# Graph network: three SAGE layers, attention, four rk steps, relational layer

A Trainium2 kernel in raw Bass, and a series of changes to it. Each change is traced through the code, then its result is given.

DVE marks each edge's node block in `member_bf`, PE counts and ranks the edges by matmul in PSUM, and GpSimd scatters the records into lists of 880 tiles of 128, one by destination ("F") and one by source ("R"). Thirteen sums over these lists follow: rows are gathered by tile ("gat F" loads them four tiles at a time), DVE builds a one-hot per tile by comparing list word 2 with the column numbers, PE multiplies into `half_of` (banks 0 to 2 or 3 to 5) over windows of eight tiles, and ACT stores each window in SBUF. During "gat F", PE also turns the one-hots in bank 7 and fetches per-node attention terms into bank 6. Dense steps, a peak pass and the relation products use the PSUM banks between the sums. Counting semaphores order the engines, and `st` waits on `step` between dependent DVE instructions.

## The inputs

The reference program's inputs, by name, type and shape:

~~~text
x: float32 [6250, 128]
src: int32 [106250]
dst: int32 [106250]
edge_attr3_4x1: float32 [106250, 4, 1]
edge_type_64: int32 [106250]
edge_weight1: float32 [106250, 1]
L0_gnn_W_self0: float32 [128, 128]
L0_gnn_W_neigh0: float32 [128, 128]
L0_gnn_b0: float32 [128]
L0_gnn_W_self1: float32 [128, 128]
L0_gnn_W_neigh1: float32 [128, 128]
L0_gnn_b1: float32 [128]
L0_gnn_W_self2: float32 [128, 128]
L0_gnn_W_neigh2: float32 [128, 128]
L0_gnn_b2: float32 [128]
L1_gnn_coeffs_t: float32 [3]
L1_gnn_lin_weight: float32 [3, 128, 128]
L1_gnn_lin_bias: float32 [3, 128]
L1_gnn_att_src: float32 [3, 1, 4, 32]
L1_gnn_att_dst: float32 [3, 1, 4, 32]
L3_gnn_weight: float32 [16, 128, 128]
L3_gnn_w_comp: float32 [64, 16]
L3_gnn_h_bias: float32 [128]
L3_gnn_loop_weight: float32 [128, 128]
~~~

## The kernel

This version passes the check below. Parts that the changes do not touch are left out, as marked.

~~~python
from contextlib import ExitStack
import concourse.bass as bass
from concourse import mybir
F32 = mybir.dt.float32
BF16 = mybir.dt.bfloat16
I32 = mybir.dt.int32
ALU = mybir.AluOpType
ACT = mybir.ActivationFunctionType
AX = mybir.AxisListType.X
P = 128
NODES = 6250
FEAT = 128
HEADS = 4
HC = FEAT // HEADS
EDGES = 106250
RELS = 64
BASES = 16
COEFS = 3
BLOCKS = -(-NODES // P)
LAST = NODES - (BLOCKS - 1) * P
ROWS = BLOCKS * P
EP = P
EC = -(-EDGES // EP)
CT = 10
CU = 6
CHUNKS = -(-EC // (CT * CU)) * CU
CI = CHUNKS // CU
CB = CT * BLOCKS
EW = CHUNKS * CT
SU = 10
SI = -(-EC // SU)
SPARE = EP * EC - EDGES
LIVE = EC - SPARE
PART_RUNS = [(0, 112), (112, P - 1)]
UNROLL = 16
HALF = UNROLL // 2
MAX_TILES = (EDGES + BLOCKS * P) // P
TILES = -(-MAX_TILES // UNROLL) * UNROLL
ITERS = TILES // UNROLL
RING = 4
W = 8
AUX = FEAT + HEADS
GB = 7
GI = BLOCKS // GB
BIG = float(2.0 ** 100)
TINY = float(2.0 ** -126)
LN_EPS = 1e-5
SLOPE = 0.2
assert 0 <= SPARE < EC and CI * CU * CT == EW and EC <= EW and GB * GI == BLOCKS
assert TILES % 8 == 0 and TILES // 8 <= P and CB <= 512
SUMS = ["sage0 F", "sage1 F", "sage2 F", "gat F",
        "rk0 F", "rk0 R", "rk1 F", "rk1 R", "rk2 F", "rk2 R", "rk3 F", "rk3 R", "rel F"]
SCALED = SUMS[3:]
ROWS_NAMED = ["sage0 F", "rk0 F", "rk0 R", "rel F"]
QUAD = 4
QUADS = TILES // QUAD
QRING = 4
WINDOW = 8
WINDOWS = TILES // WINDOW
SLOTS = 9
SLOT_BANKS = 3
PAD_BLOCKS = 44
assert TILES % PAD_BLOCKS == 0 and PAD_BLOCKS < BLOCKS
SUM_WORDS = (BLOCKS + SLOTS - 1) * AUX
WHOLE = [(0, BLOCKS)]
SEVENTHS = [(n * GB, (n + 1) * GB) for n in range(GI)]
THIRDS = [(0, 17), (17, 33), (33, BLOCKS)]
TABLES = {"sage0": WHOLE, "sage1": SEVENTHS, "sage2": SEVENTHS, "gat": SEVENTHS, "peak": WHOLE,
          "rk0": WHOLE, "rk1": THIRDS, "rk2": THIRDS, "rk3": THIRDS}
PAUSES = {"sage0 F": 5, "sage1 F": 4, "sage2 F": 14, "peak F": SI - 23}
def gnn_kernel(nc, x, src, dst, edge_attr, edge_type, edge_weight, W_self0, W_neigh0, b0, W_self1,
               W_neigh1, b1, W_self2, W_neigh2, b2, coeffs, lin_weight, lin_bias, att_src, att_dst,
               rel_weight, w_comp, h_bias, loop_weight, out):
    with ExitStack() as ctx:
        def sb(name, shape, dt=F32):
            return ctx.enter_context(nc.sbuf_tensor(name, shape, dt))
        def sem(name):
            return ctx.enter_context(nc.semaphore(name))
        def dram(name, shape, dt=F32):
            return nc.dram_tensor(name, shape, dt, kind="Internal").ap()
# ... lines 81 to 89 left out
        X = sb("X", [P, BLOCKS, FEAT])
        H = sb("H", [P, BLOCKS, FEAT])
        work = sb("work", [P, 2 * SUM_WORDS])
        K = work[:, 0:BLOCKS * FEAT].rearrange("p (b f) -> p b f", f=FEAT)
        sums_flat = {"R": work[:, 0:SUM_WORDS], "F": work[:, SUM_WORDS:]}
        SUM_OF = {key: flat.rearrange("p (b f) -> p b f", f=AUX)[:, 0:BLOCKS, :] for key, flat in sums_flat.items()}
        ACC, ACC_R = SUM_OF["F"], SUM_OF["R"]
# ... lines 97 to 119 left out
        PEAK = sb("PEAK", [P, BLOCKS, HEADS])
        ADM = sb("ADM", [P, BLOCKS, 2 * HEADS])
        REC = sb("REC", [P, BLOCKS, HEADS])
# ... lines 123 to 139 left out
        PARTS = 3
        NV = PARTS * 2 * HEADS
# ... lines 142 to 145 left out
        ADM_PARTS = hflat[:, at:at + BLOCKS * NV // 2].bitcast(BF16).rearrange("p (b k h) -> p b k h", b=BLOCKS, k=PARTS)
# ... lines 147 to 152 left out
        W_REL = work[:, 0:RELS * FEAT]
        W_MIX = work[:, 2048:2048 + RELS * FEAT]
        K_LAST = work[:, 8704:8704 + BLOCKS * FEAT].rearrange("p (b f) -> p b f", f=FEAT)
        SQ = 4 * 512
        stage = lists["R"][:, :, :].rearrange("p t w -> p (t w)")[:, 0:3 * SQ].rearrange("p (s n) -> p s n", s=3)
        bases_sb = work[0:BASES, 2048 + RELS * FEAT:2048 + RELS * FEAT + 4096].rearrange("b (i o) -> b i o", o=32)
        def place(at, n, dt=F32, p=EP):
            v = work[0:p, at:at + n]
            return v if dt == F32 else v.bitcast(dt)
# ... lines 162 to 171 left out
        earlier, ones, zeros = (work[:, at:at + n // 2].bitcast(BF16) for at, n in ((EW * 15, P), (EW * 15 + 64, P), (EW * 15 + 128, 512)))
        key_n = place(3200, CU * CT, I32)
        key_q = place(3200 + CU * CT, CU * CT, I32)
        to_row = {"F": place(0, EW, I32), "R": rows_of_list["R"][0:EP, 0:EW]}
        member_bf = work[0:EP, 850:850 + CU * CB // 2].bitcast(BF16).rearrange("p (s n) -> p s n", s=CU)
        rank_t = work[0:EP, 2330:2330 + CB]
        carry = work[:, 2830:2830 + BLOCKS]
        small = work[:, 2880:2880 + 5 * BLOCKS].rearrange("p (k b) -> p k b", k=5)
        small_i = work[:, 3150:3150 + BLOCKS].bitcast(I32)
        tile_no_i = work[:, 11060:11068].bitcast(I32)
        tile_no = work[:, 11068:11076]
        tile_blk = work[:, 11076:11084]
        tile_blk_i = work[:, 11084:11092].bitcast(I32)
        tile_slot = work[:, 11092:11100]
        tile_bank = work[:, 11500:11516].rearrange("p (k j) -> p k j", k=2)
        tile_slot_i = work[:, 11516:11524].bitcast(I32)
        tile_cmp = work[:, 11100:11100 + 8 * BLOCKS].rearrange("p (t b) -> p t b", b=BLOCKS)
        ps = ctx.enter_context(nc.psum_tensor("ps", [P, 8, 512], F32))
        half_of = [ps[:, SLOT_BANKS * n:SLOT_BANKS * (n + 1), :] for n in range(2)]
        raw_blank = sem("raw_blank")
        spare_ready = sem("spare_ready")
        raw_loaded = sem("raw_loaded")
        weights_loaded = sem("weights_loaded")
        x_loaded = sem("x_loaded")
        iotas = sem("iotas")
        consts = sem("consts")
        pads_ready = sem("pads_ready")
        pads_written = sem("pads_written")
# ... lines 200 to 260 left out
        def quads_before(name):
            return QUADS * SUMS.index(name)
        def windows_before(name):
            return WINDOWS * SUMS.index(name)
        def quad_of_rows(q):
            return rows[:, q % QRING * QUAD:(q % QRING + 1) * QUAD, :].rearrange("p t f -> p (t f)")
        def quad_there(name, q):
            return 16 * (1 if name == "gat F" else QUAD) * (q // QRING + 1)
        def table_at(eng, name):
            eng.wait_ge(table_written, 16 * parts_through(name))
        def parts_through(name):
            names = list(TABLES)
            return sum(len(TABLES[other]) for other in names[:names.index(name) + 1])
        def blocks_of_tiles(engine, t):
            _, values = nc.values_load_multi_w_load_instructions(
                block_of[0:1, t:t + UNROLL], engines=(engine,), min_val=0, max_val=BLOCKS - 1,
                skip_runtime_bounds_check_because="each is a count of BLOCKS - 1 comparisons")
            return values
        def blocks_of_body(engine, i):
            _, values = nc.values_load_multi_w_load_instructions(
                block_of[0:1, bass.ds(i * UNROLL, UNROLL)], engines=(engine,), min_val=0, max_val=BLOCKS - 1,
                skip_runtime_bounds_check_because="each is a count of BLOCKS - 1 comparisons")
            return values
        def firsts_of(engine, key, w, n):
            _, values = nc.values_load_multi_w_load_instructions(
                slot_of[key][0:1, w * WINDOW:(w + n) * WINDOW].rearrange("o (w j) -> o w j", j=WINDOW)[:, :, 0], engines=(engine,),
                min_val=0, max_val=(BLOCKS - 1) * AUX,
                skip_runtime_bounds_check_because="each is AUX times a count of BLOCKS - 1 comparisons")
            return values
        def slots_of(engine, key, w):
            _, values = nc.values_load_multi_w_load_instructions(
                slot_of[key][0:1, w * WINDOW + 1:(w + 1) * WINDOW], engines=(engine,),
                min_val=0, max_val=2 * 512 + AUX,
                skip_runtime_bounds_check_because="each block has a tile, so that eight tiles in a row are of eight blocks in a row at most")
            return values
        block = ctx.enter_context(nc.Block())
        @block.sync
        def _(sp):
# ... lines 299 to 311 left out
            for k, key in enumerate("FR"):
                sp.wait_ge(blocks_ready, k + 1)
                sp.dma_start(slot_dram[key].rearrange("(p j) -> p j", j=8), tile_slot_i[0:TILES // 8, :]).then_inc(blocks_written, 16)
                if key == "F":
                    sp.dma_start(block_dram.rearrange("(p j) -> p j", j=8), tile_blk_i[0:TILES // 8, :]).then_inc(blocks_written, 16)
                sp.wait_ge(blocks_written, 32 if key == "F" else 48)
                sp.dma_start(slot_of[key][:, :], slot_dram[key].rearrange("(o t) -> o t", o=1)).then_inc(blocks_loaded, 16)
            def load_list(k, key):
                for q in range(SU):
                    sp.wait_ge(scattered[q], 16 * len(range(q, EC, SU)) * (k + 1))
                sp.dma_start(lists[key][:, :, :].rearrange("p t w -> p (t w)"),
                             list_dram[key][0:P * TILES, :].rearrange("(p t) w -> p (t w)", p=P)).then_inc(list_loaded, 16)
            n = 0
            for name, parts in TABLES.items():
# ... lines 326 to 337 left out
                if name == "peak":
# ... lines 339 to 342 left out
                    for q in range(QUADS):
                        if q < QRING:
                            sp.wait_ge(spilled[q], 16 * (QUADS // QRING))
                        else:
                            sp.wait_ge(quad_summed, quads_before("gat F") + q - QRING + 1)
                        sp.dma_start(quad_of_rows(q), gat_rows[q]).then_inc(quad_landed["gat F"][q % QRING], 16)
                if name == "sage0":
                    for q in range(4):
# ... lines 351 to 379 left out
        def _(pool):
            nc.gpsimd.iota(iota_i[:, :], pattern=[[1, P]], base=0, channel_multiplier=0).then_inc(iotas, 1)
            nc.gpsimd.iota(part_i[:, :], pattern=[[0, 1]], base=0, channel_multiplier=1).then_inc(iotas, 1)
            nc.gpsimd.iota(tile_no_i, pattern=[[1, 8]], base=0, channel_multiplier=8).then_inc(iotas, 1)
            nc.gpsimd.iota(rows_of_list["F"][:, :], pattern=[[0, TILES // PAD_BLOCKS], [P, PAD_BLOCKS]], base=0, channel_multiplier=1).then_inc(iotas, 1)
            nc.gpsimd.iota(spare_i, pattern=[[1, SPARE]], base=LIVE, channel_multiplier=EC).then_inc(iotas, 1)
            def scatter(key, c):
                pool.indirect_dma_start(out=list_dram[key], out_offset=bass.IndirectOffsetOnAxis(ap=to_row[key][:, c:c + 1], axis=0),
                                        in_=lists[key][0:EP, c, :], in_offset=None).then_inc(scattered[c % SU], 16)
            pool.wait_ge(pads_written, 32)
            for c in range(EC):
                if c % (CU * CT) == 0:
                    pool.wait_ge(records_ready, c // (CU * CT) + 1)
                if c == LIVE:
                    pool.wait_ge(spare_ready, 1)
                scatter("F", c)
            def gathers(name, from_table):
                key, n0 = name[-1], quads_before(name)
                for q in range(QUADS):
                    if n0 + q >= QRING:
                        pool.wait_ge(quad_summed, n0 + q - QRING + 1)
                    for s in range(QUAD):
                        t = q * QUAD + s
                        pool.indirect_dma_start(out=rows[:, t % UNROLL, 0:FEAT], out_offset=None, in_=from_table,
                                                in_offset=bass.IndirectOffsetOnAxis(ap=rows_of_list[key][:, t:t + 1], axis=0)
                                                ).then_inc(quad_landed[name][q % QRING], 16)
# ... lines 406 to 438 left out
        def _(act):
# ... lines 440 to 450 left out
            def store_window(key, w, m0, firsts):
                act.wait_ge(window_summed, m0 + w + 1)
                nc.scalar.copy(sums_flat[key][:, bass.ds(firsts[w % 10], SLOTS * AUX)].rearrange("p (k f) -> p k f", k=SLOT_BANKS),
                               half_of[w % 2][:, :, 0:SLOTS * AUX // SLOT_BANKS]).then_inc(window_stored, 1)
            def store_windows(name):
                key, m0 = name[-1], windows_before(name)
                for w in range(WINDOWS):
                    if w % 10 == 0:
                        firsts = firsts_of(mybir.EngineType.Activation, key, w, 10)
                    store_window(key, w, m0, firsts)
            def root_of(k):
                act.wait_ge(variance, k + 1)
                nc.scalar.sqrt(stat[:, 2, :], stat[:, 1, :]).then_inc(root, 1)
            def peak_pass():
                for q in range(QUADS):
                    act.wait_ge(alphas_moved, q + 1)
                    if q >= 2:
                        act.wait_ge(peak_summed, q - 1)
                    for t in range(q * QUAD, (q + 1) * QUAD):
                        for h in range(HEADS - 1):
                            ins = nc.scalar.mul(diag[:, t % (2 * QUAD), h, :], ident[:, :], share[:, t, h:h + 1])
                        ins.then_inc(diag_ready, 1)
            def share_and_sums():
                m0 = windows_before("gat F")
                for i in range(ITERS + 2):
                    for g in range(UNROLL // RING):
                        if i < ITERS:
                            act.wait_ge(rows_turned, i * (UNROLL // RING) + g + 3)
                            nc.scalar.copy(member4[:, g % 2, :, :].rearrange("p t e -> p (t e)"), ps[:, 7, :]).then_inc(turned_copied, 1)
                        if g == 0 and 1 <= i <= ITERS:
                            act.wait_ge(shares_raw, i)
# ... lines 482 to 512 left out
            for g in range(GI):
                act.wait_ge(dense_turned, GI * 4 + g + 1)
                nc.scalar.copy(H[:, g * GB:(g + 1) * GB, :].rearrange("p g f -> p (g f)"),
                               ps[:, g % 4 * 2:g % 4 * 2 + 2, :].rearrange("p k f -> p (k f)")[:, 0:GB * P]).then_inc(dense_copied, 1)
            store_windows("rel F")
        class Steps:
            def __init__(self, dve):
                self.dve, self.n, self.reg, self.per = dve, 0, None, 0
            def __call__(self, ins, wait=True):
                self.n += 1
                ins.then_inc(step, 1)
                if wait:
                    self.dve.wait_ge(step, self.n if self.reg is None else self.reg * self.per + (self.n - self.skipped))
            def enter(self, reg, per, start=0):
                self.reg, self.per, self.n0, self.skipped = reg, per, self.n, per * start
            def leave(self, trips):
                assert self.n - self.n0 == self.per, (self.n - self.n0, self.per)
                self.n = self.n0 + self.per * trips
                self.reg = None
        @block.vector
        def _(dve):
            v = nc.vector
            def move(into, of):
                return v.tensor_scalar(into, of, 1.0, None, ALU.mult)
            st = Steps(dve)
            dve.sem_inc(chunk_ranked, 2)
            dve.sem_inc(fetch_read, 1)
            for view, n, at in ((src_i, 1, ROWS), (dst_i, 1, ROWS), (type_i, 1, 0), (norm_f, 1, 0.0), (attr_f, HEADS, 0.0)):
                v.memset(view[:, LIVE * n:], at).then_inc(raw_blank, 1)
            dve.wait_ge(iotas, 5)
            st(v.tensor_copy(iota[:, :], iota_i[:, :]), False)
            st(v.tensor_copy(iota_bf[:, :], iota_i[:, :]), False)
            st(v.tensor_copy(part[:, :], part_i[:, :]), False)
            st(v.tensor_copy(tile_no, tile_no_i))
            v.tensor_scalar(ident[:, :], iota[:, :], part[:, 0:1], None, ALU.is_equal).then_inc(consts, 1)
            v.tensor_scalar(earlier[:, :], iota[:, :], part[:, 0:1], None, ALU.is_gt).then_inc(consts, 1)
            v.memset(ones[:, :], 1.0).then_inc(consts, 1)
            v.memset(zeros[:, :], 0.0).then_inc(consts, 1)
            v.memset(naught[:, :], 0.0).then_inc(consts, 1)
            st(v.tensor_scalar(valid[:, :], part[:, :], float(LAST), None, ALU.is_lt), False)
            st(v.memset(X[:, BLOCKS - 1, :], 0.0), False)
            for key in "FR":
                st(v.memset(lists[key][:, :, :], 0.0))
                st(v.tensor_copy(lists[key][:, :, 0], rows_of_list["F"][:, :]), False)
                if key == "F":
                    st(v.tensor_scalar(lists[key][:, :, 1], rows_of_list["F"][:, :], float(RELS), None, ALU.mult), False)
                v.memset(lists[key][:, :, 2], -1.0).then_inc(pads_ready, 1)
            st(v.tensor_scalar(spare_i, spare_i, float(EDGES - 1), 0.0, ALU.subtract, ALU.max))
            st(v.tensor_scalar(tile_spare, spare_i, 1.0, float(P * TILES - 1), ALU.min, ALU.mult))
            st(v.tensor_tensor(spare_i, spare_i, tile_spare, ALU.add), False)
            dve.wait_ge(raw_loaded, 16 * 15)
            def blocks_of_nodes(key, near):
                st(v.tensor_scalar(key_t, near, 7, None, ALU.arith_shift_right))
                st(v.tensor_copy(hi_f[key], key_t))
            def records():
                st(v.tensor_tensor(self_f, src_i, dst_i, ALU.is_equal))
                for key, near, far in (("F", dst_i, src_i), ("R", src_i, dst_i)):
                    rec = lists[key][0:EP, 0:EW, :]
                    if key == "R":
                        blocks_of_nodes(key, near)
# ... lines 573 to 576 left out
                    st(v.tensor_tensor(rec[:, :, 0], pos_all, far, ALU.add))
                    st(v.tensor_copy(rec[:, :, 3:3 + HEADS], attr_f.rearrange("p (c h) -> p c h", h=HEADS)))
                rec = lists["F"][0:EP, 0:EW, :]
                st(v.scalar_tensor_tensor(out=rec[:, :, 1], in0=src_i, scalar=float(RELS), in1=type_i, op0=ALU.mult, op1=ALU.add))
                st(v.tensor_copy(rec[:, :, 7], norm_f))
            def members(key, i, t, m0):
                dve.wait_ge(chunk_summed, i * CU + (m0 + t + 1))
                hi = hi_f[key][:, bass.ds(i * CU * CT + t * CT, CT)].unsqueeze(2).to_broadcast([EP, CT, BLOCKS])
                v.tensor_tensor(member_bf[:, t, :].rearrange("p (c b) -> p c b", b=BLOCKS), hi,
                                iota[0:EP, 0:BLOCKS].unsqueeze(1).to_broadcast([EP, CT, BLOCKS]),
                                ALU.is_equal).then_inc(chunk_members, 1)
            blocks_of_nodes("F", dst_i)
            for k, key in enumerate("FR"):
                m0 = 2 * k * CHUNKS
                with dve.Fori(0, CI) as i:
                    for t in range(CU):
                        members(key, i, t, m0)
                if k == 0:
                    dve.wait_ge(pads_written, 32)
                    records()
                dve.wait_ge(counts_closed, k + 1)
                st(v.tensor_reduce(small[:, 0, :], ps[:, 6, 0:CB].rearrange("p (c b) -> p b c", b=BLOCKS), AX, ALU.add))
                st(v.tensor_scalar(small_i, small[:, 0, :], float(P - 1), None, ALU.add))
                st(v.tensor_scalar(small_i, small_i, 7, None, ALU.arith_shift_right))
# ... lines 601 to 615 left out
                first = tile_blk[:, 0:1]
                st(v.tensor_copy(tile_blk_i, tile_blk), False)
                st(v.tensor_scalar(tile_slot, tile_blk, first, None, ALU.subtract))
                st(v.tensor_scalar(tile_bank[:, 0, :], tile_slot, 3.0, float(512 - 3 * AUX), ALU.is_ge, ALU.mult), False)
                st(v.tensor_scalar(tile_bank[:, 1, :], tile_slot, 6.0, float(512 - 3 * AUX), ALU.is_ge, ALU.mult))
                st(v.scalar_tensor_tensor(out=tile_slot, in0=tile_slot, scalar=float(AUX), in1=tile_bank[:, 0, :], op0=ALU.mult, op1=ALU.add))
                st(v.tensor_tensor(tile_slot, tile_slot, tile_bank[:, 1, :], ALU.add))
                st(v.tensor_scalar(tile_slot[:, 0:1], first, float(AUX), None, ALU.mult))
                v.tensor_copy(tile_slot_i, tile_slot).then_inc(blocks_ready, 1)
                m0 += CHUNKS
                with dve.Fori(0, CI) as i:
                    st.enter(i, 3 * CU + 3)
                    for t in range(CU):
                        members(key, i, t, m0)
                    for t in range(CU):
                        dve.wait_ge(chunk_summed, i * CU + (m0 + t + 1 + CU))
                        rank3 = rank_t.rearrange("p (c b) -> p c b", b=BLOCKS)
                        st(v.tensor_tensor(rank3, ps[0:EP, t % 3, 0:CB].rearrange("p (c b) -> p c b", b=BLOCKS),
                                           carry[0:EP, :].unsqueeze(1).to_broadcast([EP, CT, BLOCKS]), ALU.add))
                        st(v.tensor_tensor(rank_t, rank_t, member_bf[:, t, :], ALU.mult))
                        st(v.tensor_reduce(pos_f[:, t * CT:(t + 1) * CT], rank3, AX, ALU.add), False)
                        v.tensor_tensor(carry, carry, ps[:, 3 + t % 3, 0:BLOCKS], ALU.add).then_inc(chunk_ranked, 1)
                        dve.wait_ge(chunk_ranked, i * CU + (k * CHUNKS + t + 1 + 2))
                    st(v.tensor_copy(key_n, pos_f))
                    st(v.tensor_scalar(key_q, key_n, 7, None, ALU.arith_shift_right))
                    st(v.tensor_scalar(key_n, key_n, P - 1, None, ALU.bitwise_and))
                    v.scalar_tensor_tensor(out=to_row[key][:, bass.ds(i * CU * CT, CU * CT)], in0=key_n, scalar=float(TILES),
                                           in1=key_q, op0=ALU.mult, op1=ALU.add).then_inc(records_ready, 1)
                    st.leave(CI)
# ... lines 645 to 660 left out
            def name_rows(key, word):
                if word == 1:
                    v.tensor_copy(rows_of_list[key][:, :], lists[key][:, :, 1]).then_inc(rows_named, 1)
                else:
                    v.tensor_copy(rows_of_list[key][:, :], lists[key][:, :, 0]).then_inc(rows_named, 1)
            def wide(a):
                return a.unsqueeze(2).to_broadcast([P, BLOCKS, FEAT])
            def heads(a):
                return a.rearrange("p b (h c) -> p (b h) c", c=HC)
            def over_heads(a):
                return a.rearrange("p b h -> p (b h)").unsqueeze(2).to_broadcast([P, BLOCKS * HEADS, HC])
            def norm_relu(k, K=K, parts=()):
# ... lines 673 to 679 left out
                st(v.reciprocal(stat[:, 3, :], stat[:, 2, :]))
                for lo, hi in parts:
                    v.scalar_tensor_tensor(out=H[:, lo:hi, :], in0=H[:, lo:hi, :], scalar=0.0,
                                           in1=stat[:, 3, lo:hi].unsqueeze(2).to_broadcast([P, hi - lo, FEAT]), op0=ALU.max, op1=ALU.mult).then_inc(dense_in, 1)
                if parts:
                    return None
                return v.scalar_tensor_tensor(out=H[:, :, :], in0=H[:, :, :], scalar=0.0, in1=wide(stat[:, 3, :]), op0=ALU.max, op1=ALU.mult)
            def members_of_window(name, w):
                m0, L = windows_before(name), lists[name[-1]]
                if m0 + w >= 2:
                    dve.wait_ge(window_stored, m0 + w - 1)
                for q in (2 * w, 2 * w + 1):
                    slots = slice(q % QRING * QUAD, (q % QRING + 1) * QUAD)
                    v.tensor_tensor(onehot[:, slots, :], iota[:, :].unsqueeze(1).to_broadcast([P, QUAD, P]),
                                    L[:, q * QUAD:(q + 1) * QUAD, 2].unsqueeze(2).to_broadcast([P, QUAD, P]),
                                    ALU.is_equal).then_inc(quad_members, 1)
            def scale_quad(name, q, weights, aux):
                slots, tiles = slice(q % QRING * QUAD, (q % QRING + 1) * QUAD), slice(q * QUAD, (q + 1) * QUAD)
                dve.wait_ge(quad_landed[name][q % QRING], quad_there(name, q))
                if aux is not None:
                    st(move(rows[:, slots, FEAT:AUX], aux[:, tiles, :]), False)
                at = rows[:, slots, 0:FEAT]
                if weights is None:
                    v.tensor_tensor(at, at, lists[name[-1]][:, tiles, 7].unsqueeze(2).to_broadcast([P, QUAD, FEAT]), ALU.mult).then_inc(quad_scaled, 1)
                else:
                    at = at.rearrange("p t (h c) -> p t h c", c=HC)
                    v.tensor_tensor(at, at, weights[:, tiles, :].unsqueeze(3).to_broadcast([P, QUAD, HEADS, HC]), ALU.mult).then_inc(quad_scaled, 1)
            def sums_begin(name):
                v.memset(SUM_OF[name[-1]][:, 0, :], 0.0).then_inc(sums_clear, 1)
                members_of_window(name, 0)
            def sums_end(name):
                dve.wait_ge(window_stored, windows_before(name) + WINDOWS)
            def block_sums(name, weights=None, aux=None):
                sums_begin(name)
                for w in range(WINDOWS):
                    if name in SCALED:
                        scale_quad(name, 2 * w, weights, aux)
                    if w + 1 < WINDOWS:
                        members_of_window(name, w + 1)
                    if name in SCALED:
                        scale_quad(name, 2 * w + 1, weights, aux)
                sums_end(name)
            def dense(k):
                pair, c = k < 3, GI * k
                def mean_of(g):
                    blocks = slice(g * GB, (g + 1) * GB)
                    if g >= 2:
                        dve.wait_ge(dense_turned, c + g - 1)
                    v.tensor_tensor(means[g % 2][:, :, :], ACC[:, blocks, 0:FEAT],
                                    rdeg[:, blocks].unsqueeze(2).to_broadcast([P, GB, FEAT]), ALU.mult).then_inc(dense_in, 1)
                if pair:
                    mean_of(0)
# ... lines 732 to 752 left out
            for g in range(FEAT // 8):
                dve.wait_ge(rel_mixed, g + 1)
                v.tensor_copy(W_MIX.rearrange("p (r o) -> p o r", o=FEAT)[:, g * 8:(g + 1) * 8, :],
                              ps[:, 6 + g % 2, :].rearrange("p (o r) -> p o r", r=RELS)).then_inc(rel_copied, 1)
            dve.wait_ge(list_loaded, 16)
            st(v.tensor_copy(rows_of_list["F"][:, :], lists["F"][:, :, 1]))
            v.tensor_scalar(rows_of_list["F"][:, :], rows_of_list["F"][:, :], 6, None, ALU.arith_shift_right).then_inc(rows_named, 1)
            st(v.memset(rows[:, :, FEAT:], 1.0), False)
            dve.wait_ge(rel_kept, 16)
            for k in range(3):
                block_sums(f"sage{k} F")
                if k == 0:
                    st(v.tensor_scalar(rdeg[:, :], ACC[:, :, FEAT], 1.0, None, ALU.max))
                    st(v.reciprocal(rdeg[:, :], rdeg[:, :]))
                table_at(dve, f"sage{k}")
                dense(k)
            st(v.tensor_tensor(X[:, :, :], X[:, :, :], H[:, :, :], ALU.add))
            st(norm_relu(1))
            dense(3)
            for vec, into in ((a_src, PEAK[:, :, :]), (a_dst, ADM[:, :, 0:HEADS])):
                st(v.tensor_tensor(K, H[:, :, :], vec[:, :].unsqueeze(1).to_broadcast([P, BLOCKS, FEAT]), ALU.mult))
                st(v.tensor_reduce(into, K.rearrange("p b (h c) -> p b h c", c=HC), AX, ALU.add))
            v.memset(peak_tile[:, 0, 1:2], 0.0).then_inc(table_ready, 1)
# ... lines 776 to 779 left out
            def peak_largest(q, j, blk):
                dve.wait_ge(peak_read, q + 1)
                if q or j:
                    dve.wait_ge(peak_added, q * QUAD + j)
                at = ADM[:, bass.ds(blk, 1), HEADS:].rearrange("p b h -> p (b h)")
                v.tensor_tensor(at, at, peak4[:, q % 2, j * HEADS:(j + 1) * HEADS], ALU.max).then_inc(peak_added, 1)
            def peak_operands(q, between):
# ... lines 787 to 790 left out
                move(share[:, tiles, :], rows[:, q % QRING * QUAD:(q % QRING + 1) * QUAD, FEAT:AUX]).then_inc(alphas_moved, 1)
                v.tensor_tensor(onehot[:, slots, :], numbers, node, ALU.is_equal).then_inc(peak_members, 1)
                between(0)
                v.tensor_tensor(absent[:, slots, :], numbers, node, ALU.not_equal).then_inc(peak_members, 1)
                between(1)
                dve.wait_ge(alphas_moved, q + 1)
                v.tensor_tensor(diag[:, slots, HEADS - 1, :], ident[:, :].unsqueeze(1).to_broadcast([P, QUAD, P]),
                                share[:, tiles, HEADS - 1].unsqueeze(2).to_broadcast([P, QUAD, P]), ALU.mult).then_inc(peak_members, 1)
                between(2)
            def peaks_of(q):
                dve.wait_ge(peak_summed, q + 1)
                v.tensor_reduce(peak4[:, q % 2, :], ps[:, q % 2 * QUAD:(q % 2 + 1) * QUAD, :].rearrange("p k (h e) -> p (k h) e", h=HEADS),
                                AX, ALU.max).then_inc(peak_read, 1)
# ... lines 804 to 806 left out
                def between(j):
                    if q >= 2:
                        peak_largest(q - 2, j, blk[(q - 2) % QRING * QUAD + j])
# ... lines 810 to 813 left out
            for q in (QUADS - 2, QUADS - 1):
                for j in range(QUAD):
                    peak_largest(q, j, blk[q % QRING * QUAD + j])
                if q == QUADS - 2:
                    peaks_of(QUADS - 1)
            dve.wait_ge(peak_added, TILES)
            table_at(dve, "peak")
            st(v.tensor_tensor(PEAK[:, :, :], ADM[:, :, HEADS:], ADM[:, :, 0:HEADS], ALU.add))
            st(v.scalar_tensor_tensor(out=ADM[:, :, HEADS:], in0=PEAK[:, :, :], scalar=SLOPE, in1=PEAK[:, :, :], op0=ALU.mult, op1=ALU.max))
            st(v.tensor_copy(ident_bf, ident[:, :]), False)
            st(v.tensor_copy(ADM_PARTS[:, :, 0, :], ADM[:, :, :]))
            st(v.tensor_tensor(adm_rest, ADM[:, :, :], ADM_PARTS[:, :, 0, :], ALU.subtract))
            st(v.tensor_copy(ADM_PARTS[:, :, 1, :], adm_rest))
            st(v.tensor_tensor(adm_rest, adm_rest, ADM_PARTS[:, :, 1, :], ALU.subtract))
            st(v.tensor_copy(ADM_PARTS[:, :, 2, :], adm_rest))
            def members_of(i, g):
                dve.wait_ge(rows_turned, i * (UNROLL // RING) + g + 1)
                v.tensor_tensor(onehot4[:, g % 2, :, :], iota[:, :].unsqueeze(1).to_broadcast([P, RING, P]),
                                lists["F"][:, i * UNROLL + g * RING:i * UNROLL + (g + 1) * RING, 2].unsqueeze(2).to_broadcast([P, RING, P]),
                                ALU.is_equal).then_inc(share_members, 1)
            def exponents(i):
                dve.wait_ge(fetched, i + 1)
                v.tensor_copy(parts16.rearrange("p t k h -> p (t k h)"), ps[:, 6, 0:UNROLL * NV]).then_inc(fetch_read, 1)
                dve.wait_ge(fetch_read, i + 2)
                st(v.tensor_tensor(adm16, parts16[:, :, 2, :], parts16[:, :, 1, :], ALU.add))
                st(v.tensor_tensor(adm16, adm16, parts16[:, :, 0, :], ALU.add))
                dve.wait_ge(shares_exp, i + 1)
                st(v.tensor_tensor(alpha16[:, 0, :, :], share[:, i * UNROLL:(i + 1) * UNROLL, :], adm16[:, :, 0:HEADS], ALU.add))
                st(v.scalar_tensor_tensor(out=alpha16[:, 1, :, :], in0=alpha16[:, 0, :, :], scalar=SLOPE, in1=alpha16[:, 0, :, :], op0=ALU.mult, op1=ALU.max))
                st(v.tensor_tensor(alpha16[:, 1, :, :], alpha16[:, 1, :, :], adm16[:, :, HEADS:], ALU.subtract))
                v.tensor_scalar(alpha16[:, 1, :, :], alpha16[:, 1, :, :], 0.0, None, ALU.min).then_inc(shares_raw, 1)
            for i in range(ITERS + 2):
                k = i - 2
                if k == 0:
                    sums_begin("gat F")
                if k >= 0:
                    dve.wait_ge(shares_exp, k + 2)
                for g in range(UNROLL // RING):
                    if i < ITERS:
                        members_of(i, g)
                    if k >= 0:
                        scale_quad("gat F", k * (UNROLL // QUAD) + g, share, share)
                    if g == 0 and 1 <= i <= ITERS:
                        exponents(i - 1)
                    if k >= 0 and g % 2 == 0 and 2 * k + g // 2 + 1 < WINDOWS:
                        members_of_window("gat F", 2 * k + g // 2 + 1)
            sums_end("gat F")
            st(v.tensor_scalar(REC[:, :, :], ACC[:, :, FEAT:AUX], 1e-16, None, ALU.add))
            st(v.reciprocal(REC[:, :, :], REC[:, :, :]))
            st(v.tensor_copy(H[:, :, :], ACC[:, :, 0:FEAT]))
            st(v.tensor_tensor(heads(H[:, :, :]), heads(H[:, :, :]), over_heads(REC[:, :, :]), ALU.mult))
            st(v.tensor_tensor(X[:, :, :], X[:, :, :], H[:, :, :], ALU.add))
            name_rows("F", 0)
            st(norm_relu(2))
            v.tensor_scalar(H[:, BLOCKS - 1, :], H[:, BLOCKS - 1, :], valid[:, 0:1], None, ALU.mult).then_inc(table_ready, 1)
            dve.wait_ge(table_ready, parts_through("rk0"))
            st(v.tensor_tensor(X[:, :, :], X[:, :, :], H[:, :, :], ALU.add))
            for k in range(4):
                if k:
                    table_at(dve, f"rk{k}")
                for key in "FR":
                    if k == 0 and key == "R":
                        dve.wait_ge(list_loaded, 32)
                        name_rows("R", 0)
                    attr = lists[key][:, :, 3:3 + HEADS]
                    block_sums(f"rk{k} {key}", weights=attr, aux=attr if k == 0 else None)
                n = AUX if k == 0 else FEAT
                for lo, hi in THIRDS:
                    A, count = ACC[:, lo:hi, 0:FEAT], hi - lo
# ... lines 883 to 900 left out
            for u in range(4):
                dve.wait_ge(rel_product, u + 1)
                if u == 3:
                    dve.wait_ge(rel_written[0], 16)
                v.tensor_copy(stage[:, u % 3, :], ps[:, 4 * (u % 2):4 * (u % 2) + 4, :].rearrange("p k f -> p (k f)")).then_inc(rel_staged, 1)
            def three_blocks(i, last):
                for n in range(12):
                    dve.wait_ge(rel_product, i * 12 + (5 + n))
                    dve.wait_ge(rel_written[(n + 1) % 3], i * 64 + 16 * ((4 + n) // 3))
                    v.tensor_copy(stage[:, (n + 1) % 3, :], ps[:, 4 * (n % 2):4 * (n % 2) + 4, :].rearrange("p k f -> p (k f)")).then_inc(rel_staged, 1)
                    if n % 4 == 3 and not last:
                        move(held[:, n // 4, :], H[:, bass.ds(i * 3 + (4 + n // 4), 1), :].rearrange("p b f -> p (b f)")).then_inc(block_held, 1)
            with dve.Fori(0, (BLOCKS - 1) // 3 - 1) as i:
                three_blocks(i, False)
            three_blocks((BLOCKS - 1) // 3 - 1, True)
            dve.wait_ge(rel_staged, 4 * BLOCKS)
            for g in range(GI):
                dve.wait_ge(dense_out, GI * 4 + g + 1)
                bank = g % 4 * 2
                v.tensor_tensor(H[:, g * GB:(g + 1) * GB, :], ps[:, bank:bank + 2, :].rearrange("p k f -> p (k f)")[:, 0:GB * P].rearrange("p (g f) -> p g f", f=FEAT),
                                bias[:, 4, :].unsqueeze(1).to_broadcast([P, GB, FEAT]), ALU.add).then_inc(loop_added, 1)
            dve.wait_ge(loop_added, GI)
            block_sums("rel F")
            for lo, hi in THIRDS:
                A, xv = ACC[:, lo:hi, 0:FEAT], X[:, lo:hi, :]
                st(v.tensor_tensor(A, A, H[:, lo:hi, :], ALU.add))
                v.scalar_tensor_tensor(out=xv, in0=A, scalar=0.0, in1=xv, op0=ALU.max, op1=ALU.add).then_inc(result_ready, 1)
        @block.tensor
        def _(pe):
            mm, tr = nc.tensor.matmul, nc.tensor.transpose
            pe.sem_inc(chunk_summed, CU)
            pe.sem_inc(rows_turned, 2)
            pe.wait_ge(consts, 5)
            for k in range(2):
                mm(ps[:, 6, 0:CB], ones[0:EP, :], zeros[0:EP, 0:CB], start=True, stop=False)
                with pe.Fori(0, CI) as i:
                    for t in range(CU):
                        pe.wait_ge(chunk_members, i * CU + (2 * k * CHUNKS + t + 1))
                        mm(ps[:, 6, 0:CB], ones[0:EP, :], member_bf[:, t, :], start=False, stop=False, skip_group_check=True).then_inc(chunk_summed, 1)
                mm(ps[:, 6, 0:CB], ones[0:EP, :], zeros[0:EP, 0:CB], start=False, stop=True).then_inc(counts_closed, 1)
                with pe.Fori(0, CI) as i:
                    for t in range(CU):
# ... lines 943 to 955 left out
            pe.wait_ge(gat_mixed, 4)
            tr(ps[:, 7, 0:FEAT], mean[:, 0, :], ident[:, :]).then_inc(gat_turned, 1)
            for g in range(FEAT // 8):
                pe.wait_ge(bases_loaded, 16 * (g // 4 + 1))
# ... lines 960 to 964 left out
            def sum_quad(name, w, second, width, offsets):
# ... lines 966 to 986 left out
                if second:
                    if m0 + w:
                        pe.wait_ge(window_stored, m0 + w)
                    mm(half[:, 0:width], ident[:, :], sums_flat[key][:, bass.ds(offsets["firsts"][w % 2], width)],
                       start=False, stop=True, skip_group_check=True).then_inc(window_summed, 1)
            def block_sums(name, width=FEAT):
                offsets = {}
                pe.wait_ge(sums_clear, SUMS.index(name) + 1)
                for w in range(WINDOWS):
                    for second in range(2):
                        sum_quad(name, w, second, width, offsets)
            def turn(dst_bank, of, j):
                return tr(ps[:, dst_bank + j // 4, (j % 4) * P:(j % 4 + 1) * P], of, ident[:, :])
# ... lines 1000 to 1042 left out
            for i in range(ITERS + 2):
                if i < ITERS:
                    blk = blocks_of_tiles(mybir.EngineType.PE, i * UNROLL)
                for g in range(UNROLL // RING):
                    if i < ITERS:
                        pe.wait_ge(share_members, i * (UNROLL // RING) + g + 1)
                        for t in range(RING):
                            ins = mm(ps[:, 7, t * P:(t + 1) * P], onehot4[:, g % 2, t, :], ident_bf, start=True, stop=True)
                        ins.then_inc(rows_turned, 1)
                    if i >= 2:
                        if i == 2 and g == 0:
                            pe.wait_ge(sums_clear, SUMS.index("gat F") + 1)
                        sum_quad("gat F", (i - 2) * 2 + g // 2, g % 2, AUX, offsets)
                    if i < ITERS:
                        pe.wait_ge(turned_copied, i * (UNROLL // RING) + g + 1)
                        if g == 0:
                            pe.wait_ge(fetch_read, i + 1)
# ... lines 1060 to 1077 left out
            def product(n, slot):
                q = n % 4
                for c in range(4):
                    ins = mm(ps[:, 4 * (n % 2) + c, :], held[:, slot, :],
                             W_REL[:, (4 * q + c) * 512:(4 * q + c + 1) * 512], start=True, stop=True)
                ins.then_inc(rel_product, 1)
# ... lines 1084 to 1103 left out
_INS = ["x", "src", "dst", "edge_attr3_4x1", "edge_type_64", "edge_weight1", "L0_gnn_W_self0", "L0_gnn_W_neigh0", "L0_gnn_b0",
# ... lines 1105 to 1107 left out
def kernel(**inputs):
# ... lines 1109 to 1114 left out
    for name in _INS:
        a = _np.ascontiguousarray(inputs[name])
        arrays[f"in_{name}_dram"] = a
        args.append(nc.dram_tensor(f"in_{name}_dram", a.shape, _mybir.dt.from_np(a.dtype), kind="ExternalInput").ap())
    args.append(nc.dram_tensor("out_0_dram", (NODES, FEAT), _mybir.dt.float32, kind="ExternalOutput").ap())
# ... lines 1120 to 1123 left out
~~~

## The check

Each version is built for the chip and then run in the instruction-level simulator with its race detector on. The run must end, and the outputs must be finite and agree with the reference within bounds. A version can fail by a data race (a PSUM bank conflict among them), a semaphore race, a deadlock, NaN or inf, wrong values, a read of memory that it has not written, or a refusal by the build. The simulator fills memory that was never written with NaN and refuses most reads of bytes that still belong to an earlier tile.

## Change 1, to the kernel above

~~~diff
--- before.py
+++ after.py
@@ -187,6 +187,8 @@
         tile_slot_i = work[:, 11516:11524].bitcast(I32)
         tile_cmp = work[:, 11100:11100 + 8 * BLOCKS].rearrange("p (t b) -> p t b", b=BLOCKS)
         ps = ctx.enter_context(nc.psum_tensor("ps", [P, 8, 512], F32))
+        numbers_of = {"gat F": ps[:, 6, 512 - P:512]}
+        numbers_ps = ps[:, 7, 512 - P:512]
         half_of = [ps[:, SLOT_BANKS * n:SLOT_BANKS * (n + 1), :] for n in range(2)]
         raw_blank = sem("raw_blank")
         spare_ready = sem("spare_ready")
@@ -542,6 +544,7 @@
             dve.wait_ge(iotas, 5)
             st(v.tensor_copy(iota[:, :], iota_i[:, :]), False)
             st(v.tensor_copy(iota_bf[:, :], iota_i[:, :]), False)
+            st(v.tensor_copy(numbers_ps, iota_i[:, :]), False)
             st(v.tensor_copy(part[:, :], part_i[:, :]), False)
             st(v.tensor_copy(tile_no, tile_no_i))
             v.tensor_scalar(ident[:, :], iota[:, :], part[:, 0:1], None, ALU.is_equal).then_inc(consts, 1)
@@ -583,7 +586,7 @@
                 dve.wait_ge(chunk_summed, i * CU + (m0 + t + 1))
                 hi = hi_f[key][:, bass.ds(i * CU * CT + t * CT, CT)].unsqueeze(2).to_broadcast([EP, CT, BLOCKS])
                 v.tensor_tensor(member_bf[:, t, :].rearrange("p (c b) -> p c b", b=BLOCKS), hi,
-                                iota[0:EP, 0:BLOCKS].unsqueeze(1).to_broadcast([EP, CT, BLOCKS]),
+                                numbers_ps[0:EP, 0:BLOCKS].unsqueeze(1).to_broadcast([EP, CT, BLOCKS]),
                                 ALU.is_equal).then_inc(chunk_members, 1)
             blocks_of_nodes("F", dst_i)
             for k, key in enumerate("FR"):
@@ -630,9 +633,10 @@
                     for t in range(CU):
                         dve.wait_ge(chunk_summed, i * CU + (m0 + t + 1 + CU))
                         rank3 = rank_t.rearrange("p (c b) -> p c b", b=BLOCKS)
-                        st(v.tensor_tensor(rank3, ps[0:EP, t % 3, 0:CB].rearrange("p (c b) -> p c b", b=BLOCKS),
-                                           carry[0:EP, :].unsqueeze(1).to_broadcast([EP, CT, BLOCKS]), ALU.add))
-                        st(v.tensor_tensor(rank_t, rank_t, member_bf[:, t, :], ALU.mult))
+                        ahead = ps[0:EP, t % 3, 0:CB]
+                        ahead3 = ahead.rearrange("p (c b) -> p c b", b=BLOCKS)
+                        st(v.tensor_tensor(ahead3, ahead3, carry[0:EP, :].unsqueeze(1).to_broadcast([EP, CT, BLOCKS]), ALU.add))
+                        st(v.tensor_tensor(rank_t, ahead, member_bf[:, t, :], ALU.mult))
                         st(v.tensor_reduce(pos_f[:, t * CT:(t + 1) * CT], rank3, AX, ALU.add), False)
                         v.tensor_tensor(carry, carry, ps[:, 3 + t % 3, 0:BLOCKS], ALU.add).then_inc(chunk_ranked, 1)
                         dve.wait_ge(chunk_ranked, i * CU + (k * CHUNKS + t + 1 + 2))
@@ -686,11 +690,12 @@
                 return v.scalar_tensor_tensor(out=H[:, :, :], in0=H[:, :, :], scalar=0.0, in1=wide(stat[:, 3, :]), op0=ALU.max, op1=ALU.mult)
             def members_of_window(name, w):
                 m0, L = windows_before(name), lists[name[-1]]
+                numbers = iota[:, :] if name == "gat F" else numbers_ps
                 if m0 + w >= 2:
                     dve.wait_ge(window_stored, m0 + w - 1)
                 for q in (2 * w, 2 * w + 1):
                     slots = slice(q % QRING * QUAD, (q % QRING + 1) * QUAD)
-                    v.tensor_tensor(onehot[:, slots, :], iota[:, :].unsqueeze(1).to_broadcast([P, QUAD, P]),
+                    v.tensor_tensor(onehot[:, slots, :], numbers.unsqueeze(1).to_broadcast([P, QUAD, P]),
                                     L[:, q * QUAD:(q + 1) * QUAD, 2].unsqueeze(2).to_broadcast([P, QUAD, P]),
                                     ALU.is_equal).then_inc(quad_members, 1)
             def scale_quad(name, q, weights, aux):
@@ -759,6 +764,7 @@
             v.tensor_scalar(rows_of_list["F"][:, :], rows_of_list["F"][:, :], 6, None, ALU.arith_shift_right).then_inc(rows_named, 1)
             st(v.memset(rows[:, :, FEAT:], 1.0), False)
             dve.wait_ge(rel_kept, 16)
+            st(v.tensor_copy(numbers_ps, iota[:, :]))
             for k in range(3):
                 block_sums(f"sage{k} F")
                 if k == 0:
@@ -868,6 +874,7 @@
             v.tensor_scalar(H[:, BLOCKS - 1, :], H[:, BLOCKS - 1, :], valid[:, 0:1], None, ALU.mult).then_inc(table_ready, 1)
             dve.wait_ge(table_ready, parts_through("rk0"))
             st(v.tensor_tensor(X[:, :, :], X[:, :, :], H[:, :, :], ALU.add))
+            st(v.tensor_copy(numbers_ps, iota[:, :]))
             for k in range(4):
                 if k:
                     table_at(dve, f"rk{k}")
@@ -920,6 +927,7 @@
                 v.tensor_tensor(H[:, g * GB:(g + 1) * GB, :], ps[:, bank:bank + 2, :].rearrange("p k f -> p (k f)")[:, 0:GB * P].rearrange("p (g f) -> p g f", f=FEAT),
                                 bias[:, 4, :].unsqueeze(1).to_broadcast([P, GB, FEAT]), ALU.add).then_inc(loop_added, 1)
             dve.wait_ge(loop_added, GI)
+            st(v.tensor_copy(numbers_ps, iota[:, :]))
             block_sums("rel F")
             for lo, hi in THIRDS:
                 A, xv = ACC[:, lo:hi, 0:FEAT], X[:, lo:hi, :]
~~~

The change keeps a copy of the column numbers in bank 7 of `ps` as `numbers_ps` for `members` and most of `members_of_window`, and adds `carry` to the ranks in PSUM. Two things are to be checked: whether nothing overwrites `numbers_ps` between a copy and its last read, and whether `chunk_ranked` frees banks 0 to 2 only after `ahead` is last read.

`numbers_ps` is columns 384 to 511 of bank 7. The opening copy is the third `st` call, and the wait at `tile_no`, the fifth, covers it. Counting writes `ps[:, 6, 0:CB]` and ranking hands DVE banks 0 to 5, so `members` finds its numbers. The relation mix fills `ps[:, 6 + g % 2, :]`; DVE drains it through `rel_mixed` 16 and then copies `iota` again. Windows use banks 0 to 5. The matmuls of a dense step over GB = 7 blocks fill 896 columns, ending at column 383 of their second bank. "gat F" overwrites bank 7 but reads `iota`, and further copies precede the rk sums and "rel F". Every read is served, and during these reads PE and ACT work in banks 0 to 6, so bank 7 sees no collision.

The add into `ahead3` and the multiply reading `ahead` each pass through `st`, which waits on `step`. Only afterwards is the carry add issued, the instruction with `.then_inc(chunk_ranked, 1)`. Each increment therefore follows the last use of bank `t % 3`. The version it starts from also left an old sum in that bank, so PE overwrites it, and a DVE write does not alter `has_written`.

Verdict: it passes the check.

Result: the version passed the check.

## Change 2, on top of change 1

~~~diff
--- before.py
+++ after.py
@@ -187,7 +187,6 @@
         tile_slot_i = work[:, 11516:11524].bitcast(I32)
         tile_cmp = work[:, 11100:11100 + 8 * BLOCKS].rearrange("p (t b) -> p t b", b=BLOCKS)
         ps = ctx.enter_context(nc.psum_tensor("ps", [P, 8, 512], F32))
-        numbers_of = {"gat F": ps[:, 6, 512 - P:512]}
         numbers_ps = ps[:, 7, 512 - P:512]
         half_of = [ps[:, SLOT_BANKS * n:SLOT_BANKS * (n + 1), :] for n in range(2)]
         raw_blank = sem("raw_blank")
@@ -633,10 +632,9 @@
                     for t in range(CU):
                         dve.wait_ge(chunk_summed, i * CU + (m0 + t + 1 + CU))
                         rank3 = rank_t.rearrange("p (c b) -> p c b", b=BLOCKS)
-                        ahead = ps[0:EP, t % 3, 0:CB]
-                        ahead3 = ahead.rearrange("p (c b) -> p c b", b=BLOCKS)
-                        st(v.tensor_tensor(ahead3, ahead3, carry[0:EP, :].unsqueeze(1).to_broadcast([EP, CT, BLOCKS]), ALU.add))
-                        st(v.tensor_tensor(rank_t, ahead, member_bf[:, t, :], ALU.mult))
+                        st(v.tensor_tensor(rank3, ps[0:EP, t % 3, 0:CB].rearrange("p (c b) -> p c b", b=BLOCKS),
+                                           carry[0:EP, :].unsqueeze(1).to_broadcast([EP, CT, BLOCKS]), ALU.add))
+                        st(v.tensor_tensor(rank_t, rank_t, member_bf[:, t, :], ALU.mult))
                         st(v.tensor_reduce(pos_f[:, t * CT:(t + 1) * CT], rank3, AX, ALU.add), False)
                         v.tensor_tensor(carry, carry, ps[:, 3 + t % 3, 0:BLOCKS], ALU.add).then_inc(chunk_ranked, 1)
                         dve.wait_ge(chunk_ranked, i * CU + (k * CHUNKS + t + 1 + 2))
~~~

The change sends the rank sum back to `rank_t` in SBUF, removes the unread `numbers_of`, and keeps `numbers_ps` for the membership comparisons. Two things are to be checked: whether each chunk's use of `rank_t` ends before the next chunk's add writes it, and whether `numbers_ps` holds the column numbers at every read by `members` and `members_of_window`.

Each chunk's add writes `rank_t` and its multiply rewrites it in place, both with a `step` wait. `tensor_reduce` then reads `rank3` without one, and the carry add follows. DVE next waits for `chunk_ranked` at `i * CU + (k * CHUNKS + t + 1 + 2)`: the two primed counts plus every chunk through this one. The Trainium skill's PSUM page states that VectorE's queue is strict FIFO, so the reduce ahead of the completed carry add has taken its input. The next add is issued after that wait. Steps per trip are 6 × 3 + 3 = 21, as `st.enter(i, 3 * CU + 3)` says, and `rank_t` ends at word 2819, before `carry` at 2830.

`numbers_ps` is filled before the wait at `tile_no`, and counting and ranking use banks 6 and 0 to 5. After the mix overwrites bank 7, `iota` is copied again once `rel_kept` arrives. Between sage sums, the matmuls of a dense step over seven blocks stop at column 383 of their second bank. "gat F" reads `iota`, and fresh copies precede the rk sums and "rel F". The dictionary removed had no reader.

Verdict: it passes the check.

Result: the version passed the check.

## Change 3, on top of change 1

~~~diff
--- before.py
+++ after.py
@@ -690,7 +690,7 @@
                 return v.scalar_tensor_tensor(out=H[:, :, :], in0=H[:, :, :], scalar=0.0, in1=wide(stat[:, 3, :]), op0=ALU.max, op1=ALU.mult)
             def members_of_window(name, w):
                 m0, L = windows_before(name), lists[name[-1]]
-                numbers = iota[:, :] if name == "gat F" else numbers_ps
+                numbers = numbers_of.get(name, numbers_ps)
                 if m0 + w >= 2:
                     dve.wait_ge(window_stored, m0 + w - 1)
                 for q in (2 * w, 2 * w + 1):
@@ -826,6 +826,7 @@
             table_at(dve, "peak")
             st(v.tensor_tensor(PEAK[:, :, :], ADM[:, :, HEADS:], ADM[:, :, 0:HEADS], ALU.add))
             st(v.scalar_tensor_tensor(out=ADM[:, :, HEADS:], in0=PEAK[:, :, :], scalar=SLOPE, in1=PEAK[:, :, :], op0=ALU.mult, op1=ALU.max))
+            st(v.tensor_copy(numbers_of["gat F"], iota[:, :]), False)
             st(v.tensor_copy(ident_bf, ident[:, :]), False)
             st(v.tensor_copy(ADM_PARTS[:, :, 0, :], ADM[:, :, :]))
             st(v.tensor_tensor(adm_rest, ADM[:, :, :], ADM_PARTS[:, :, 0, :], ALU.subtract))
~~~

The change copies the column numbers into bank 6 of `ps` and has `members_of_window` read them there for "gat F", while `members_of` still reads `iota`. Two things are to be checked: whether those window reads are ordered against PE's fetch matmuls into bank 6, and whether `numbers_of["gat F"]` lies outside every column written there until the last "gat F" window.

DVE issues `sums_begin("gat F")` at i = 2, after `members_of(1, 3)`. The first window waits for `window_stored` at 330 + 0 - 1 = 329, already met because `sums_end("sage2 F")` waited for 330. `members_of(1, 3)` waits for `rows_turned` 8, which is two primed counts plus six turns, so the turn at i = 1, g = 1 releases it. PE signals that turn before the same group's fetch.

For that fetch, PE awaits `share_members` 6 and `turned_copied` 6; its `fetch_read` 2 was met by `exponents(0)`. The DVE instructions behind these waits all precede `members_of(1, 2)`. PE's first `sum_quad` for this sum comes at i = 2, later still. So the fetch writes bank 6 while nothing orders it against the window's two comparisons, which read bank 6.

The columns themselves are disjoint: 16 tiles of NV = 24 fill 0 to 383, and the numbers sit at 384 to 511. The Trainium skill's PSUM page states that disjoint columns of one bank and quadrant still collide. The window read and the fetch are a data race.

Verdict: it fails with a data race.

Result: the version failed with a data race.

~~~text
PsumBankConflict: PSUM bank conflict (core 0): PE WRITE(ps) and the earlier DVE READ(ps) both use PSUM bank 6, partitions 0-31, and nothing orders them: the earlier instruction is DVE instruction #4018 and engine PE is only synchronized with DVE instructions through #4013. Two engines may not access one 2048-byte PSUM bank within the same 32-partition quadrant at the same time, reads included and whether or not their bytes overlap (here partitions 0-127 on DVE and 0-127 on PE): the bank is one single-ported RAM per partition and the hardware does not arbitrate. On trn2 the NEFF runs to completion and NRT reports TRAINIUM_NC_ERROR_TYPE_PSUM_COLLISION (NRT_EXEC_COMPLETED_WITH_ERR, code 1004), a colliding read can return corrupted data and a colliding Activation or DVE write is mostly dropped; measured for every pairing of a PE write, an Activation read or write and a DVE read or write in one block, clean across quadrants and across banks. Order the two with a semaphore wait, or put them on different banks. (neuron-cc's scheduler fences such pairs, in a pass concourse does not run; Tile serializes the accesses to each PSUM bank.)
[cut]
~~~
